# A change to a kernel

A Trainium2 kernel in Tile for eight cores. Each change is traced through the code before it is run; then its result is given, and at the end why.

## The inputs

From the reference program:

~~~python
kernel_name = 'mk_adj_preln_d2_adj_r2_426c06'
_drawn_inputs = setup_float32
def setup_float32(seed: int=0):
    np.random.seed(seed)
    _w = jnp.asarray
    def _rec_inputs():
        import jax
        import jax.numpy as jnp
        _gk = jax.random.key(0)
        x = -0.000929 + 1 * jax.random.normal(jax.random.fold_in(_gk, 1), (8192, 64), jnp.float32)
        _a = jax.random.bernoulli(jax.random.fold_in(_gk, 2), 0.000244141, (8192, 8192))
        _a = jnp.logical_or(_a, jnp.eye(8192, dtype=bool))
        _af = _a.astype(jnp.float32)
        _af = _af * jax.random.uniform(jax.random.fold_in(_gk, 3), (8192, 8192), jnp.float32, 0.05, 1)
        adj = _af
        return (x, adj)
    x, adj = _rec_inputs()
    def _L0_gnn_setup():
        import jax, jax.numpy as jnp
        import numpy as np
        HOP = 2
        N = 8192
        HIDDEN = 64
        key = jax.random.key(0)
        k1, k2, k3 = jax.random.split(key, 3)
        user_embs = jax.random.normal(k1, (N, HIDDEN), dtype=jnp.float32)
        adj = jax.random.uniform(k2, (N, N), dtype=jnp.float32)
        limit = float(np.sqrt(6.0 / (2 * HIDDEN + HIDDEN)))
        W = jax.random.uniform(k3, (HOP, 2 * HIDDEN, HIDDEN), dtype=jnp.float32, minval=-limit, maxval=limit)
        return {'user_embs': user_embs, 'adj': adj, 'W': W}
    _L0_gnn_all = _L0_gnn_setup()
    _L0_gnn_in = {k: v for k, v in _L0_gnn_all.items() if k in ('W',)}
    del _L0_gnn_all
    def _L1_gnn_setup():
        import jax, jax.numpy as jnp
        import numpy as np
        N = 8192
        NFEAT = 64
        NHID = 64
        key = jax.random.key(0)
        k1, k2, k3, k4 = jax.random.split(key, 4)
        x = jax.random.normal(k1, (N, NFEAT), dtype=jnp.float32)
        adj_matrix = jax.random.uniform(k2, (N, N), dtype=jnp.float32)
        degree_norm = jax.random.uniform(k3, (N, 1), dtype=jnp.float32)
        W = jax.random.normal(k4, (NFEAT, NHID), dtype=jnp.float32) / np.sqrt(NFEAT)
        b = jnp.zeros((NHID,), dtype=jnp.float32)
        return {'x': x, 'adj_matrix': adj_matrix, 'degree_norm': degree_norm, 'W': W, 'b': b}
    _L1_gnn_all = _L1_gnn_setup()
    _L1_gnn_in = {k: v for k, v in _L1_gnn_all.items() if k in ('W', 'b')}
    del _L1_gnn_all
    return {'x': x, 'adj': adj, 'L0_gnn_W': _L0_gnn_in['W'], 'L1_gnn_W': _L1_gnn_in['W'], 'L1_gnn_b': _L1_gnn_in['b']}
def setup_float32(seed=0):
    import zlib
    import numpy as np
    out = dict(_drawn_inputs(seed))
    spreads = {'L1_gnn_b': (0.0, 0.1)}
    factors = {}
    for name, (base, spread) in spreads.items():
        noise = np.random.default_rng([zlib.crc32(name.encode()), seed]).standard_normal(out[name].shape)
        drawn = base * np.exp(spread * noise) if base else spread * noise
        out[name] = jnp.asarray(drawn.astype(out[name].dtype))
    for name, factor in factors.items():
        out[name] = (out[name] * factor).astype(out[name].dtype)
    return out
def setup_inputs():
    return {k: jnp.asarray(v).astype(jnp.bfloat16) for k, v in setup_float32(0).items()}
~~~

## The kernel

This version passes the check below.

~~~python
import concourse.bass as bass
import concourse.tile as tile
from concourse import mybir
from concourse.masks import make_identity
BF = mybir.dt.bfloat16
FP = mybir.dt.float32
ALU = mybir.AluOpType
ACT = mybir.ActivationFunctionType
ENG = mybir.EngineType
GROUPS = [list(range(8))]
EPS = 1e-5
ZSCALE = 3.4e38
ZVAL = 1.1283791671
NSG = 4
ROUND = 12582912.0
def input_shard_spec():
    return {}
def kernel(tc, ins, outs):
    nc = tc.nc
    x, adj, W0, W1, bias = (ins[k] for k in ("x", "adj", "L0_gnn_W", "L1_gnn_W", "L1_gnn_b"))
    out = outs[0]
    pid_sp = nc.sync.partition_id()
    adj_v = adj[:, :].rearrange("(q i s) (b f) -> s b i q f", i=32, s=64, b=4)
    x_v = x[:, :].rearrange("(p s) f -> p s f", s=64)
    out_v = out[:, :].rearrange("(p r s) f -> p r s f", r=8, s=8)
    with (
        tc.sbuf_pool(name="const", bufs=1) as const,
        tc.sbuf_pool(name="big", bufs=1) as big,
        tc.sbuf_pool(name="work", bufs=2) as work,
        tc.psum_pool(name="hop", bufs=4) as hop,
        tc.psum_pool(name="misc", bufs=2) as misc,
    ):
        Y1 = const.tile([128, 8, 512], BF, name="Y1")
        Y2A = const.tile([128, 8, 192], BF, name="Y2A")
        Y2 = {i: const.tile([128, 8, 64], BF, name="Y2_%d" % i) for i in range(5, 8)}
        Y2B = const.tile([128, 8, 128], BF, name="Y2B")
        stages = [const.tile([128, 2048], BF, name="st_%d" % i) for i in range(6)]
        nst = [0]
        pieces = ((0, 1), (1, 2), (2, 4), (4, 6), (6, 8))
        H3 = [Y1[:].rearrange("p r f -> p (r f)")[:, 512 * a:512 * b].rearrange("p (r f) -> p r f", r=8)
              for a, b in pieces]
        G = [stages[4 + i][:].rearrange("p (r f) -> p r f", r=8) for i in range(2)]
        dests = [Y1[:], Y2A[:], Y2B[:]] + [y[:] for y in Y2.values()] + H3 + G
        xo = const.tile([128, 8, 64], BF, name="xo")
        nc.sync.dma_start(out=xo[:], in_=x_v[:, bass.ds(pid_sp * 8, 8), :])
        wl = const.tile([128, 5, 64], BF, name="wl")
        for hh in range(2):
            sl = slice(64 * hh, 64 * hh + 64)
            nc.gpsimd.dma_start(out=wl[sl, 0:4, :], in_=W0[:, :, :].rearrange("k (u f) m -> f (k u) m", f=64))
            nc.gpsimd.dma_start(out=wl[sl, 4, :], in_=W1[:, :])
        brow = const.tile([1, 2, 64], BF, name="brow")
        for hh in range(2):
            nc.gpsimd.dma_start(out=brow[:, hh, :], in_=bias[None, :])
        ident = const.tile([128, 128], BF, name="ident")
        mhalf = const.tile([128, 8], FP, name="mhalf")
        nc.gpsimd.memset(mhalf[:], -0.5)
        warm = const.tile([128, 2], FP, name="warm")
        nc.scalar.activation(warm[:, 0:1], mhalf[:, 0:1], ACT.Derivative_Erf)
        make_identity(nc, ident[:])
        ones = const.tile([128, 128], BF, name="ones")
        nc.gpsimd.memset(ones[:], 1.0)
        identf = const.tile([128, 128], FP, name="identf")
        make_identity(nc, identf[:])
        selq = const.tile([128, 32], FP, name="selq")
        for b in range(4):
            nc.gpsimd.tensor_copy(selq[32 * b:32 * b + 32, :], identf[32 * b:32 * b + 32, 32 * b:32 * b + 32])
        BD = const.tile([128, 5, 128], BF, name="BD")
        nc.gpsimd.memset(BD[:], 0.0)
        for hh in range(2):
            sl = slice(64 * hh, 64 * hh + 64)
            nc.scalar.copy(BD[sl, 0:5, sl], wl[sl, :, :])
        W0T, WL = BD[:, 0, :], BD[:, 4, :]
        AT = big.tile([128, 8, 32, 256], BF, name="AT")
        AT32 = AT[:].bitcast(FP)
        with (
            tc.collective(replica_groups=GROUPS, shared_outs=dests, sems=16) as cc,
            tc.manual_schedule(engines={ENG.PE, ENG.DVE, ENG.Activation, ENG.Pool}),
        ):
            S_Y1, S_Y2, S_H3, S_G = cc.sems[0], cc.sems[1:6], cc.sems[6:11], cc.sems[11:16]
            def exchange(dst, src, sem):
                inc = cc.remote_dma_broadcast_einops(dst, src, remote_sem=sem, repeat="R p f -> S p R f")
                cc.wait_inc(sem, inc, acquire=[dst])
            def load(s, q):
                st = stages[nst[0] % 6]
                nst[0] += 1
                nc.sync.dma_start(
                    out=st[:], in_=adj_v[bass.ds(pid_sp * 8 + s, 1), :, :, q, :].rearrange("o b i f -> (o b) i f"))
                return st
            dact = const.tile([128, 4, 8], FP, name="dact")
            nc.gpsimd.memset(dact[:], 0.0)
            def transpose(st, s, q):
                nc.vector.transpose(
                    out=AT32[:, (s % 2) * 4 + s // 2, :, 32 * q:32 * q + 32],
                    in_=st[:].bitcast(FP).rearrange("p (j J) -> p J j", J=32),
                )
            dzero = const.tile([128, 4, 8], FP, name="dzero")
            nc.gpsimd.memset(dzero[:], 2048.0 * ZVAL)
            def count_zeros(st, s, q):
                sg = work.tile([128, 2048], BF, tag="sg", name="sg", bufs=NSG)
                nc.scalar.activation(sg[:], st[:], ACT.Derivative_Erf, scale=ZSCALE, accum_out=dzero[:, q, s:s + 1])
            def count_act(st, s, q):
                sg = work.tile([128, 2048], BF, tag="sg", name="sg", bufs=NSG)
                nc.scalar.activation(sg[:], st[:], ACT.Sign)
                yield
                nc.scalar.activation(sg[:], sg[:], ACT.Square, accum_out=dact[:, q, s:s + 1])
            def count_dve(st, s, q):
                nc.vector.tensor_scalar(st[:], st[:], 0.0, 0.0, ALU.not_equal, ALU.add, accum_out=dact[:, q, s:s + 1])
            def hop_block(pt, Y, lo, sp, s, start, stop, col=None):
                col = s % 2 if col is None else col
                sl = slice(64 * col, 64 * col + 64)
                for R in range(8):
                    c = 8 * R + sp
                    nc.tensor.matmul(
                        pt[:, sl], AT[:, (s % 2) * 4 + s // 2, c // 2, c % 2::2], Y[:, R, lo:lo + 64],
                        start=start and R == 0, stop=stop and R == 7, skip_group_check=True)
            pre = const.tile([128, 8, 64], FP, name="pre")
            cpad = [const.tile([128, 2, 64], BF, name="cpad_%d" % i) for i in range(2)]
            def ln_stats(src, n, dt):
                st6 = work.tile([128, n, 6], FP, tag="ln6_%d" % n, name="ln6", bufs=4 if n < 8 else 1)
                mv = work.tile([128, n, 2], FP, tag="lnmv_%d" % n, name="lnmv", bufs=4 if n < 8 else 1)
                for i in range(n):
                    nc.vector.bn_stats(st6[:, i, :], src[:, i, :])
                for i in range(n):
                    nc.vector.bn_aggr(mv[:, i, :], st6[:, i, :])
                if n == 8:
                    cen = pre
                elif n == 1:
                    cen = cpad.pop(0)
                else:
                    cen = work.tile([128, n, 64], dt, tag="lnc_%d" % n, name="lnc", bufs=3)
                for i in range(n):
                    nc.vector.tensor_scalar(cen[:, i, :], src[:, i, :], mv[:, i, 0:1], 0.0, ALU.subtract, ALU.max)
                ve = work.tile([128, n], FP, tag="lnve_%d" % n, name="lnve", bufs=4 if n < 8 else 1)
                nc.vector.tensor_scalar(ve[:], mv[:, :, 1], EPS, None, ALU.add)
                rs = work.tile([128, n], FP, tag="lnrs_%d" % n, name="lnrs", bufs=4 if n < 8 else 1)
                nc.gpsimd.tensor_tensor(rs[:], ve[:], mhalf[:, 0:n], ALU.pow)
                return cen, rs
            h0 = const.tile([128, 8, 64], BF, name="h0")
            cen0, rs0 = ln_stats(xo, 8, FP)
            sts = {(0, q): load(0, q) for q in range(4)}
            transpose(sts[0, 0], 0, 0)
            transpose(sts[0, 1], 0, 1)
            for i in range(8):
                nc.vector.tensor_scalar(h0[:, i, :], cen0[:, i, :], rs0[:, i:i + 1], None, ALU.mult)
            h0T = const.tile([128, 4, 128], BF, name="h0T")
            ps = misc.tile([128, 512], BF, tag="m", name="ps_t")
            for t in range(4):
                nc.tensor.transpose(ps[:, t * 128:(t + 1) * 128], h0[:, 2 * t:2 * t + 2, :], ident[:])
            nc.scalar.copy(h0T[:].rearrange("p a b -> p (a b)"), ps[:])
            ps = misc.tile([128, 512], FP, tag="m", name="ps_y")
            for t in range(4):
                nc.tensor.matmul(ps[:, t * 128:(t + 1) * 128], h0T[:, t, :], W0T, start=True, stop=True)
            y1 = const.tile([128, 512], BF, name="y1")
            nc.scalar.copy(y1[:], ps[:])
            exchange(Y1[:], y1[:], S_Y1)
            ps = misc.tile([128, 64], FP, tag="m", name="ps_br")
            nc.tensor.matmul(ps[:], ones[0:1, :], brow[:, 0, :], start=True, stop=True)
            brep = const.tile([128, 64], FP, name="brep")
            nc.scalar.copy(brep[:], ps[:])
            x1 = const.tile([128, 4, 128], BF, name="x1")
            nc.gpsimd.memset(x1[:], 0.0)
            for c in cpad:
                nc.gpsimd.memset(c[:], 0.0)
            x1T = const.tile([128, 4, 128], BF, name="x1T")
            nc.gpsimd.memset(x1T[:], 0.0)
            y2 = const.tile([128, 8, 64], BF, name="y2")
            pt2 = [hop.tile([128, 128], FP, tag="hop", name="hop2") for _ in range(4)]
            acc1 = []
            def hop1(s):
                t, half = s // 2, s % 2
                sl = slice(64 * half, 64 * half + 64)
                if s in (0, 3):
                    acc1.append(hop.tile([128, 192], FP, tag="h1a", name="h1a", bufs=1))
                if s < 5:
                    pt = acc1[s // 3][:, 64 * (s % 3):64 * (s % 3) + 64]
                else:
                    pt = hop.tile([128, 64], FP, tag="hop1", name="hop1", bufs=1)[:]
                nc.tensor.matmul(pt, h0T[:, t, :], BD[:, 1, sl], start=s in (0, 3, 5, 6, 7), stop=False,
                                 skip_group_check=True)
                for c in range(64):
                    R, sp = c // 8, c % 8
                    nc.tensor.matmul(
                        pt, AT[:, half * 4 + t, c // 2, c % 2::2], Y1[:, R, 64 * sp:64 * sp + 64],
                        start=False, stop=(c == 63 and s in (2, 4, 5, 6, 7)), skip_group_check=True)
                return pt
            def post_batch(lo, hi, Y, sem):
                n, t0 = hi - lo, lo // 2
                ts = range(t0, (hi + 1) // 2)
                nc.scalar.activation(x1[:].rearrange("p a b -> p (a b)")[:, 64 * lo:64 * hi],
                                     acc1[lo // 3][:, 0:64 * n], ACT.Tanh)
                ps = misc.tile([128, 256], BF, tag="m", name="ps_x1")
                for t in ts:
                    nc.tensor.transpose(ps[:, 128 * (t - t0):128 * (t - t0) + 128], x1[:, t, :], ident[:])
                yield
                nc.scalar.copy(x1T[:, t0:t0 + len(ts), :].rearrange("p a b -> p (a b)"), ps[:, 0:128 * len(ts)])
                ps = misc.tile([128, 256], FP, tag="m", name="ps_y2")
                for t in ts:
                    a, b = max(lo, 2 * t), min(hi, 2 * t + 2)
                    nc.tensor.matmul(ps[:, 64 * (a - lo):64 * (b - lo)], x1T[:, t, :],
                                     BD[:, 2, 64 * (a - 2 * t):64 * (b - 2 * t)], start=t == t0,
                                     stop=t == ts[-1], skip_group_check=True)
                ya = y2[:, lo:hi, :].rearrange("p a b -> p (a b)")
                nc.scalar.copy(ya, ps[:, 0:64 * n])
                exchange(Y[:], ya, sem)
            def post1(s, pt):
                t, half = s // 2, s % 2
                sl = slice(64 * half, 64 * half + 64)
                nc.scalar.activation(x1[:, t, sl], pt, ACT.Tanh)
                ps = misc.tile([128, 128], BF, tag="m", name="ps_x1")
                nc.tensor.transpose(ps[:], x1[:, t, :], ident[:])
                yield
                nc.scalar.copy(x1T[sl, t, :], ps[sl, :])
                ps = misc.tile([128, 64], FP, tag="m", name="ps_y2")
                nc.tensor.matmul(ps[:], x1T[:, t, :], BD[:, 2, sl], start=True, stop=True)
                nc.scalar.copy(y2[:, s, :], ps[:])
                exchange(Y2[s][:], y2[:, s, :], S_Y2[s - 3])
            def hop2(sp, s, stop=False):
                Y, lo = (Y2A, 64 * sp) if sp < 3 else (Y2B, 64 * (sp - 3)) if sp < 5 else (Y2[sp], 0)
                hop_block(pt2[s // 2], Y, lo, sp, s, sp == 0 and s % 2 == 0, stop)
            def residual2(s):
                sl = slice(64 * (s % 2), 64 * (s % 2) + 64)
                nc.tensor.matmul(pt2[s // 2][:, sl], x1T[:, s // 2, :], BD[:, 3, sl], start=False, stop=False,
                                 skip_group_check=True)
            fill = []
            def run(n=99):
                while fill and n > 0:
                    hop2(*fill.pop(0))
                    n -= 1
            late = {
                3: [(sp, s) for s in range(4) for sp in range(3)],
                4: [(sp, 4) for sp in range(3)],
                5: [(sp, 5) for sp in range(3)] + [(sp, s) for sp in (3, 4) for s in range(6)],
                6: [(sp, 6) for sp in range(5)] + [(5, s) for s in range(7)],
            }
            ZEROS = {(s, q) for s in range(4) for q in range(3)} | {(4, 0), (4, 3)}
            SIGNS = {(5, 2), (5, 3), (6, 0), (6, 1)}
            COUNTS = {(s, 3) for s in range(4)} | {(4, 1), (5, 0), (5, 1)}
            squares = []
            pend = None
            for s in range(8):
                for q in range(4):
                    if (s, q) not in sts:
                        sts[s, q] = load(s, q)
                    st = sts[s, q]
                    if s > 0 or q >= 2:
                        transpose(st, s, q)
                    if (s, q) in ZEROS:
                        count_zeros(st, s, q)
                        if (s, q) in ((3, 0), (4, 3)):
                            nc.scalar.activation(warm[:, 1:2], mhalf[:, 0:1], ACT.Tanh)
                    elif (s, q) in COUNTS:
                        count_dve(st, s, q)
                    elif (s, q) in SIGNS:
                        squares.append(count_act(st, s, q))
                        next(squares[-1])
                    if (s, q) == (4, 3):
                        count_dve(sts[4, 2], 4, 2)
                    if (s, q) == (6, 1):
                        next(squares.pop(0), None)
                    if q == 0 and pend is not None:
                        run(2)
                        next(pend)
                        run(2)
                        next(pend, None)
                        pend = None
                        while s == 7 and squares:
                            next(squares.pop(0), None)
                    if q == 0:
                        run()
                pt = hop1(s)
                if s == 2:
                    pend = post_batch(0, 3, Y2A, S_Y2[0])
                elif s == 4:
                    pend = post_batch(3, 5, Y2B, S_Y2[1])
                elif s > 4:
                    pend = post1(s, pt)
                fill += late.get(s, [])
            for q in range(4):
                count_dve(sts[7, q], 7, q)
            hop2(6, 0)
            next(pend)
            hop2(6, 1)
            hop2(6, 2)
            for _ in pend:
                pass
            for s in range(3, 7):
                hop2(6, s)
            for s in range(8):
                residual2(s)
            hop2(0, 7)
            xn = const.tile([128, 8, 64], FP, name="xn")
            zz = const.tile([128, 8, 64], BF, name="zz")
            base = const.tile([128, 8, 64], FP, name="base")
            x2s = y1[:].rearrange("p (a b) -> p a b", a=8)
            def x2_tanh(a, b):
                c = 64 * (a % 2)
                nc.scalar.activation(x2s[:, a:b, :].rearrange("p a b -> p (a b)"),
                                     pt2[a // 2][:, c:c + 64 * (b - a)], ACT.Tanh)
            def x2_stats(a, b):
                nc.vector.tensor_tensor(xn[:, a:b, :], x2s[:, a:b, :], xo[:, a:b, :], ALU.add)
                return ln_stats(xn[:, a:b, :], b - a, BF)
            def z_block(k, cen, rs):
                a, b = pieces[k]
                n = 64 * (b - a)
                pc = hop.tile([128, 128], BF, tag="hop1", name="ps_c", bufs=1)
                nc.tensor.transpose(pc[:], cen[:].rearrange("p a b -> p (a b)"), ident[:])
                cT = work.tile([128, 128], BF, tag="cT", name="cT")
                nc.scalar.copy(cT[:], pc[:])
                yield
                ps = misc.tile([128, 128], FP, tag="m", name="ps_z")
                nc.tensor.matmul(ps[:, 0:n], cT[:], WL[:, 0:n], start=True, stop=True)
                for z in range(b - a):
                    nc.scalar.mul(zz[:, a + z, :], ps[:, 64 * z:64 * z + 64], rs[:, z:z + 1])
                exchange(H3[k], zz[:, a:b, :].rearrange("p a b -> p (a b)"), S_H3[k])
                yield
                for z in range(b - a):
                    nc.scalar.mul(base[:, a + z, :], ps[:, 64 * z:64 * z + 64], rs[:, z:z + 1])
            pt3 = []
            def hop3(sp, s, stop=False):
                k = next(i for i, (a, b) in enumerate(pieces) if a <= sp < b)
                hop_block(pt3[s % 4], H3[k], 64 * (sp - pieces[k][0]), sp, s, sp == 0 and s < 4, stop, s // 4)
            def hop3_rest(s):
                for sp in range(3, 8):
                    hop3(sp, s, stop=(sp == 7 and s >= 4))
            hop2(7, 0)
            x2_tanh(0, 1)
            for sp in range(1, 5):
                hop2(sp, 7)
            hop2(7, 1, stop=True)
            x2_tanh(1, 2)
            hop2(5, 7)
            z0 = z_block(0, *x2_stats(0, 1))
            next(z0)
            hop2(6, 7)
            hop2(7, 2)
            next(z0)
            hop2(7, 3, stop=True)
            x2_tanh(2, 4)
            z1 = z_block(1, *x2_stats(1, 2))
            hop2(7, 4)
            next(z1)
            hop2(7, 5, stop=True)
            x2_tanh(4, 6)
            next(z0, None)
            next(z1)
            hop2(7, 6)
            hop2(7, 7, stop=True)
            x2_tanh(6, 8)
            z2 = z_block(2, *x2_stats(2, 4))
            next(z2)
            next(z1, None)
            pt3.extend(hop.tile([128, 128], FP, tag="hop", name="hop3") for _ in range(4))
            hop3(0, 0)
            next(z2)
            z3 = z_block(3, *x2_stats(4, 6))
            z4 = z_block(4, *x2_stats(6, 8))
            hop3(0, 1)
            next(z3)
            next(z2, None)
            hop3(0, 2)
            hop3(0, 3)
            next(z3)
            next(z4)
            next(z3, None)
            for s in range(4, 8):
                hop3(0, s)
            hop3(1, 0)
            next(z4)
            next(z4, None)
            for q in range(2, 4):
                count_dve(sts[6, q], 6, q)
            rnd = work.tile([128, 4, 8], FP, tag="rnd", name="rnd", bufs=1)
            nc.vector.tensor_scalar(rnd[:], dzero[:], 1.0 / ZVAL, ROUND, ALU.mult, ALU.add)
            nc.vector.tensor_scalar(rnd[:], rnd[:], -1.0, ROUND + 2048.0, ALU.mult, ALU.add)
            nc.vector.tensor_tensor(dact[:], dact[:], rnd[:], ALU.add)
            nc.vector.tensor_tensor(base[:], base[:], brep[:].unsqueeze(1).to_broadcast([128, 8, 64]), ALU.add)
            for s in range(1, 8):
                hop3(1, s)
            for s in range(7):
                hop3(2, s)
            hop3(2, 7)
            dn = misc.tile([128, 8], FP, tag="m", name="ps_dn")
            for q in range(4):
                nc.tensor.matmul(dn[32 * q:32 * q + 32, :], selq[:], dact[:, q, :],
                                 start=True, stop=True, skip_group_check=True)
            for sp in range(3, 6):
                hop3(sp, 0)
            hop3(6, 0)
            hop3(7, 0)
            dnat = const.tile([128, 8], FP, name="dnat")
            nc.vector.tensor_scalar(dnat[:], dn[:], 1.0, None, ALU.max)
            nc.gpsimd.tensor_tensor(dnat[:], dnat[:], mhalf[:], ALU.pow)
            nc.vector.tensor_scalar(dnat[:], dnat[:], -1.0, None, ALU.mult)
            og = const.tile([128, 8, 64], BF, name="og")
            for t in range(4):
                for s in (2 * t, 2 * t + 1):
                    if s > 0:
                        hop3_rest(s)
                    col = 64 * (s // 4)
                    nc.vector.scalar_tensor_tensor(
                        pre[:, s, :], pt3[s % 4][:, col:col + 64], dnat[:, s:s + 1], base[:, s, :], ALU.mult, ALU.add)
                    nc.vector.scalar_tensor_tensor(og[:, s, :], pre[:, s, :], 0.0, xn[:, s, :], ALU.max, ALU.add)
                    if t == 3:
                        lo = 64 * (s - 4)
                        exchange(G[1][:, :, lo:lo + 64], og[:, s, :], S_G[s - 3])
                if t < 3:
                    exchange(G[t // 2][:, :, 128 * (t % 2):128 * (t % 2) + 128],
                             og[:, 2 * t:2 * t + 2, :].rearrange("p a b -> p (a b)"), S_G[t])
                if t % 2 == 1:
                    nc.sync.dma_start(
                        out=out_v[:, :, 2 * t - 2:2 * t + 2, :].rearrange("p r s f -> p r (s f)"), in_=G[t // 2])
~~~

## The check

Each version is built for the chip and then run in the instruction-level simulator with its race detector on. The run must end, and the outputs must be finite and agree with the reference within bounds. A version can fail by a data race, a semaphore race, a deadlock, NaN or inf, wrong values, a read of memory that it has not written, or a refusal by the build. The simulator fills memory that was never written with NaN and refuses most reads of bytes that still belong to an earlier tile. Tile gives a tile its slot at its first write; tiles of one tag take their slots in the order in which the code first writes them, while other ready work may be reordered; a deadlock over slots is found when the kernel is built.

## Change 1, to the kernel above

~~~diff
--- before.py
+++ after.py
@@ -11,7 +11,7 @@
 EPS = 1e-5
 ZSCALE = 3.4e38
 ZVAL = 1.1283791671
-NSG = 4
+NSG = 3
 ROUND = 12582912.0
 def input_shard_spec():
     return {}
@@ -34,7 +34,7 @@
         Y2A = const.tile([128, 8, 192], BF, name="Y2A")
         Y2 = {i: const.tile([128, 8, 64], BF, name="Y2_%d" % i) for i in range(5, 8)}
         Y2B = const.tile([128, 8, 128], BF, name="Y2B")
-        stages = [const.tile([128, 2048], BF, name="st_%d" % i) for i in range(6)]
+        stages = [const.tile([128, 2048], BF, name="st_%d" % i) for i in range(7)]
         nst = [0]
         pieces = ((0, 1), (1, 2), (2, 4), (4, 6), (6, 8))
         H3 = [Y1[:].rearrange("p r f -> p (r f)")[:, 512 * a:512 * b].rearrange("p (r f) -> p r f", r=8)
@@ -81,7 +81,7 @@
                 inc = cc.remote_dma_broadcast_einops(dst, src, remote_sem=sem, repeat="R p f -> S p R f")
                 cc.wait_inc(sem, inc, acquire=[dst])
             def load(s, q):
-                st = stages[nst[0] % 6]
+                st = stages[nst[0] % 7]
                 nst[0] += 1
                 nc.sync.dma_start(
                     out=st[:], in_=adj_v[bass.ds(pid_sp * 8 + s, 1), :, :, q, :].rearrange("o b i f -> (o b) i f"))
~~~

### Trace

1. Hunks in order.
 - `NSG = 4` to `3`: pool `work`, tag `sg`, tiles [128, 2048] BF of 4096 B per partition; users are `count_zeros` and `count_act`.
 - `stages` from 6 to 7 const tiles of 4096 B. `G` still names `stages[4 + i]`, so `stages[4]` and `stages[5]`.
 - `load` indexes `nst[0] % 7`, which changes which stage holds which (s, q).

2. Space. One added stage is +4096 B per partition and one dropped `sg` slot is -4096 B. The net is 0, so no new space question arises.

3. Load mapping. Loads are issued in order n = 4s + q, the first four before the loop. (0,0) goes to stage 0, (1,2) to n=6, stage 6, and (1,3) to n=7, stage 0 again. Middle: (4,2), n=18, stage 4. Last: (6,1) n=25 stage 4, (6,2) n=26 stage 5, (6,3) n=27 stage 6, then (7,0) to (7,3) stages 0 to 3. Formerly (6,2) and (6,3) sat in stages 2 and 3, and (7,0), (7,1) in stages 4 and 5.

4. Is a stage reloaded before its late reader? `count_dve(sts[4, 2], 4, 2)` is written at (4,3), n=19, and stage 4 is next loaded at n=25. The Sign reading stage n%7 is written in its own trip. Stages 5 and 6 take no load after n=26 and n=27, so `count_dve(sts[6, q], 6, q)` finds its data as far as loads go. Local reuse is ordered by Tile's tracked dependencies.

5. Does `G[1]`, now the stage of (6,2), meet that late count? The loop `for q in range(2, 4): count_dve(sts[6, q], 6, q)` is written after `next(z4)` has issued the exchange of `H3[4]`. A peer's write into `G[1]` at t = 2 needs that peer's hop 3, which needs this core's `H3[4]`, but nothing printed makes `H3[4]` wait for this core's count of (6,2). The `H3[4]` chain needs the z4 statistics, the transpose, `cT`, the matmul and `zz`. A peer's own WAR wait covers only its own stage 5. Formerly stages 4 and 5 held row s = 7, counted before `x2_stats` on VectorE, hence before any `H3` send. The inside of the `cc` call, such as a ready signal, is not printed, so this stays a possible cross-core race on stage 5.

6. Slots of `sg` with three buffers, ordinary users first. `count_zeros` writes and finishes with its tile in one ScalarE instruction, so a slot is released before the next ScalarE instruction needs it. The fourteen `ZEROS` tiles rotate over three slots without a cycle.

7. The `SIGNS` users: `count_act` writes `nc.scalar.activation(sg[:], st[:], ACT.Sign)`, yields, and only on the second `next` runs `Square` on the same tile. From Sign to Square the tile keeps its slot. How many are open at once?
 - (5,2): append, first `next`: 1 open.
 - (5,3): 2 open.
 - (6,0): 3 open. The `q == 0` branch runs `pend`, but its drain reads `while s == 7 and squares`, false at s = 6.
 - (6,1): `squares.append(count_act(st, s, q))` and `next(squares[-1])` come before `if (s, q) == (6, 1): next(squares.pop(0), None)`. The fourth Sign is thus written while the first three Squares are all still later in the code.
 
8. With four slots that fourth Sign had its own. With three it needs the slot of (5,2), whose last accessor is the Square popped a few lines below. Could that Square go ahead of the Sign? Both are `nc.scalar` instructions, and `tc.manual_schedule(engines={ENG.PE, ENG.DVE, ENG.Activation, ENG.Pool})` lists Activation, so the written order is the ScalarE order; the Trainium skill (VectorE, ScalarE and GpSimdE queues strict FIFO, PSUM page) gives no reordering in the engine either. The Sign waits for a release that stands behind it on its own queue. No other `sg` tile is live to be freed: the last `count_zeros` is (4,3), and (5,0), (5,1) use `count_dve`.

9. Remaining places. The drain at s = 7 would pop the other three Squares, after the cycle is already closed. `dact` columns for (5,2) to (6,1) are written only by those Squares. No shape, operand or semaphore index changed.

10. Weighing. The slot cycle at (6,1) is certain in the fixed ScalarE order and is found while the kernel is built, before any simulated run. The cross-core race on stage 5 would show only in a run. Forecast: the build should report a deadlock over the `sg` slots, the fourth Sign waiting on the Square of (5,2).

Verdict before the run: it deadlocks (chance of passing: 4 in 100).

### Result

The version deadlocked.

~~~text
concourse.bass_interp.DeadlockException: Deadlock detected!
Tile sg_1002 (needed by I-1003, InstActivation from kernel.py::103) is waiting for a slot of tag 'sg' (without tag= or offset=, a tile's tag is its name) of pool 'work' (bufs=3); all of that tag's slots are held by sg_795, sg_799, sg_869.
If the tiles on a line above must be live at the same time, raise bufs= for their tag or give some of them another tag.
Core 0, ins I-1004, InstActivation from kernel.py::105 deadlocked waiting for instruction I-1003, InstActivation from kernel.py::103 to start in instruction I-1004
Core 0, ins I-1093, InstActivation from kernel.py::208 deadlocked waiting for instruction I-1004, InstActivation from kernel.py::105 to start in instruction I-1093
Core 0, ins I-1095, InstMatmult from kernel.py::210 deadlocked waiting for instruction I-1093, InstActivation from kernel.py::208 to complete in instruction I-1095
Core 0, ins I-1096, InstMatmult from kernel.py::113 deadlocked waiting for instruction I-1095, InstMatmult from kernel.py::210 to start in instruction I-1096
Core 0, ins I-1097, InstMatmult from kernel.py::113 deadlocked waiting for instruction I-1096, InstMatmult from kernel.py::113 to start in instruction I-1097
Core 0, ins I-1098, InstMatmult from kernel.py::113 deadlocked waiting for instruction I-1097, InstMatmult from kernel.py::113 to start in instruction I-1098
Core 0, ins I-1102, InstMatmult from kernel.py::113 deadlocked waiting for instruction I-1101, InstMatmult fro
~~~

## Trying a fix

Steps 7 and 8 found it: sg_1002, needed by I-1003, is the fourth Sign; sg_795, sg_799 and sg_869 hold the three slots, and Square I-1004 waits behind I-1003. Popping that Square first keeps NSG = 3. Step 5's stage 5 exposure also needs G moved off late-counted tiles.

~~~diff
--- before.py
+++ after.py
@@ -40,5 +40,5 @@
         H3 = [Y1[:].rearrange("p r f -> p (r f)")[:, 512 * a:512 * b].rearrange("p (r f) -> p r f", r=8)
               for a, b in pieces]
-        G = [stages[4 + i][:].rearrange("p (r f) -> p r f", r=8) for i in range(2)]
+        G = [stages[i][:].rearrange("p (r f) -> p r f", r=8) for i in range(2)]
         dests = [Y1[:], Y2A[:], Y2B[:]] + [y[:] for y in Y2.values()] + H3 + G
         xo = const.tile([128, 8, 64], BF, name="xo")
@@ -252,10 +252,10 @@
                         count_dve(st, s, q)
                     elif (s, q) in SIGNS:
+                        if (s, q) == (6, 1):
+                            next(squares.pop(0), None)
                         squares.append(count_act(st, s, q))
                         next(squares[-1])
                     if (s, q) == (4, 3):
                         count_dve(sts[4, 2], 4, 2)
-                    if (s, q) == (6, 1):
-                        next(squares.pop(0), None)
                     if q == 0 and pend is not None:
                         run(2)
~~~

The Square of (5,2) now precedes the Sign of (6,1), so at most three sg tiles are open and the rest drain at s = 7. G on stages 0 and 1 lands on (7,0) and (7,1), the blocks it lay on before the change, both counted on VectorE before any H3 statistics. Space is unchanged. The remaining risk is a cross-core order that depended on something not printed, and it looks small. Chance of passing: 91 in 100.

The patched version passed the check.

The run confirms that the patch cures the slot cycle with `NSG = 3` and seven stages kept; the patched version was not run on a chip. For the slots it only swaps two ScalarE instructions; its other hunk moves `G`. That the stage 5 exposure "needs G moved" is not shown: no run tested the `G` hunk alone. Of the two `G` stages only stage 5 held a late-counted tile; stage 4 held (6,1), read by its `Sign`.

## Why change 1 failed

A tile keeps its slot until its last accessor; that is Tile's rule. The fixed order of the two instructions comes from Activation's place in `tc.manual_schedule`. Before the change `NSG = 4` gave the fourth open tile a slot of its own, so the `Sign` could come before the first `Square` without waiting for it.

On a chip. The build stops while the instructions are being ordered, so no program exists and nothing reaches a chip.

The trace in hindsight. Steps 7 and 8 decided it, and both hold; the message bears them out.

Step 9 says that the `dact` columns for (5,2) to (6,1) are written only by those Squares. That is false as worded: the `memset` of `dact` and the later `tensor_tensor` that adds `rnd` write them too. The Squares alone put the counts there, and nothing in the deadlock turns on it.

Step 5 rested in part on the unprinted inside of the `cc` call, and said so. The build stopped first, so its race on stage 5 was not run and stays open. The patched version does not have that form of it: its `G` names stages 0 and 1, which hold (7,0) and (7,1), and `count_dve(sts[7, q], 7, q)` reads those before `x2_stats`.

To carry over. When a tag's `bufs` is lowered, go to each first write of a tile of that tag and count the new tile together with the earlier ones whose last use is still to come. Where the accesses are on a manually scheduled engine, the written order is the order to count in, and the count must not exceed `bufs`. A generator's `yield` between two uses of a tile is one place where such a last use is easily missed.
